# A change to a kernel

A Trainium2 kernel in Tile for eight cores. Each change is traced through the code before it is run; then its result is given, and at the end why.

## The inputs

From the reference program:

~~~python
kernel_name = 'mk_xattn_ffn_d1_seqx_r2_feb909'
~~~

The reference program's inputs, by name, type and shape, before any split over the cores:

~~~text
x: bfloat16 [8, 512, 512]
ctx_1024: bfloat16 [8, 120, 512]
L0_xattn_Wk: bfloat16 [512, 512]
L0_xattn_Wv: bfloat16 [512, 512]
L0_xattn_bv: bfloat16 [512]
L0_xattn_Wq: bfloat16 [512, 512]
L0_xattn_bq: bfloat16 [512]
L0_xattn_Wo: bfloat16 [512, 512]
L0_xattn_bo: bfloat16 [512]
L0_ffn_Wg: bfloat16 [512, 8]
L0_ffn_bg: bfloat16 [8]
L0_ffn_W1: bfloat16 [8, 512, 512]
L0_ffn_b1: bfloat16 [8, 512]
L0_ffn_W2: bfloat16 [8, 512, 512]
L0_ffn_b2: bfloat16 [8, 512]
~~~

## The kernel

This version passes the check below. Lines that stand in the diff are not repeated here, as marked.

~~~python
from concourse import mybir, bass
import concourse.tile as tile
from concourse.masks import make_identity, make_upper_triangular
from concourse.libnrt import get_dma_mask_from_physical, logical_to_physical_core_id, PhysicalAddress
AF = mybir.ActivationFunctionType
ALU = mybir.AluOpType
AX = mybir.AxisListType
BF = mybir.dt.bfloat16
F16 = mybir.dt.float16
F32 = mybir.dt.float32
# ... lines 11 to 17 stand in the diff
    return {"x": (B, None, None), "ctx_1024": (B, None, None)}
def kp_view(t):
    return t.rearrange("(k p) n -> p k n", p=128)
def fl(a):
    return a.rearrange("p a b -> p (a b)")
def kernel(tc, ins, outs):
    nc = tc.nc
    with (
        tc.sbuf_pool(name="const", bufs=1) as cp,
        tc.sbuf_pool(name="wts", bufs=1) as wp,
        tc.sbuf_pool(name="act", bufs=1) as ap,
        tc.sbuf_pool(name="tmp", bufs=2) as tp,
        tc.tile_pool(name="psum", bufs=2, space=bass.MemoryType.PSUM) as pp,
    ):
        body(tc, nc, ins, outs, cp, wp, ap, tp, pp)
def body(tc, nc, ins, outs, cp, wp, ap, tp, pp):
    out = outs[0]
    PE, DVE, ACT, POOL = nc.tensor, nc.vector, nc.scalar, nc.gpsimd
    names = {"n": 0}
    def ps(tag, dt=F32, shape=(128, 2, 512)):
        names["n"] += 1
        return pp.tile(list(shape), dt, name=f"u{tag}{names['n']}", tag=tag)
    def psT(tag):
        return ps(tag, BF, (128, 4, 512))
# ... lines 42 to 48 stand in the diff
    b1 = cp.tile([128, 8, 512], BF, name="b1")
    b2 = cp.tile([8, 512], BF, name="b2")
# ... lines 51 to 64 stand in the diff
            PE.matmul(dst[:, 0:w], lhsT=ones[:, 0:128], rhs=ones[:, 0:w], start=True, stop=True)
    with tc.sbuf_pool(name="attn", bufs=1) as aa, tc.manual_schedule():
        x = aa.tile([128, 4, 512], BF, name="x")
        xv = kp_view(ins["x"][0])
        for g in range(2):
            nc.sync.dma_start(out=x[:, 2 * g:2 * g + 2], in_=xv[:, 2 * g:2 * g + 2])
        ctx = aa.tile([S, 512], BF, name="ctx")
        nc.scalar.dma_start(out=ctx[:], in_=ins["ctx_1024"][0])
        nc.scalar.dma_start(out=wg[:], in_=kp_view(ins["L0_ffn_Wg"]))
# ... lines 74 to 119 stand in the diff
        ctxT = aa.tile([128, 4, S], BF, name="ctxT")
# ... lines 121 to 153 stand in the diff
                for dc in range(4):
                    PE.matmul(p[:, ec, 0:S], lhsT=WT[:, dc, ec * 128:(ec + 1) * 128], rhs=ctxT[:, dc], start=(dc == 0), stop=(dc == 3))
            return p
# ... lines 157 to 255 stand in the diff
        nb2 = ap.tile([128, 4], F32, name="nb2")
        sd2 = ap.tile([128, 4], F32, name="sd2")
        za = ap.tile([128, 4, 8], F32, name="za")
        z = ap.tile([128, 4, 8], F32, name="z")
# ... lines 260 to 310 stand in the diff
    ps, psT, K, ireg, xn2, P, W1, W2, b1, b2, ident, ones, x2, oh, ohT, mp, xp, warm = (
        L[k] for k in "ps psT K ireg xn2 P W1 W2 b1 b2 ident ones x2 oh ohT mp xp warm".split())
    def load(engine, n):
        _, v = nc.values_load_multi_w_load_instructions(ireg[0:1, 0:n], engines=[engine], skip_runtime_bounds_check_because=SAFE)
        return v
    def shapes(eng, specs):
        one = K[eng.engine, 1]
        specs = [[tuple(K[eng.engine, v] if isinstance(v, int) and v > 0 else v for v in d) for d in s] for s in specs]
        specs = [s + [(one, one)] * (4 - len(s)) for s in specs]
        hs = [eng.shape_register(i) for i in range(len(specs))]
        for i in range(0, len(specs), 4):
            eng.move_shape(hs[i:i + 4], specs[i:i + 4])
        return hs
# ... lines 324 to 347 stand in the diff
    def copies(e):
        if e >= 8:
            return
        xds[e] = []
        for g in range(2):
            d = xp.tile([128, 2, 2, 512], BF, name="xd")
# ... lines 354 to 362 stand in the diff
    PT = mp.tile([128, 4, 512], BF, name="PT")
    pt = psT("b")
    for s in range(4):
        for t in range(4):
            PE.transpose(pt[:, s, t * 128:(t + 1) * 128], P[:, t, s * 128:(s + 1) * 128], ident[:])
    po = ps("b", BF, (128, 4, 128))
    for t in range(4):
        PE.transpose(po[0:8, t], oh[:, t], ident[:])
    copies(2)
    copies(3)
    hT = mp.tile([128, 8, 4, 512], BF, name="hT")
    for e in range(8):
        if e == 0:
            ACT.copy(ohT[:], po[0:8])
            DVE.tensor_copy(fl(PT[:, 0:2]), fl(pt[:, 0:2]))
        if e == 1:
            DVE.tensor_copy(fl(PT[:, 2:4]), fl(pt[:, 2:4]))
        if e >= 2:
            copies(e + 2)
        for g in range(2):
            p = ps("ab"[g] if e >= 6 else "b")
            for i in range(2):
                o = p[:, i].shape_from_register(sh_pe[e])
                ic = 2 * g + i
# ... lines 387 to 416 stand in the diff
                t = 2 * g + i
# ... lines 418 to 424 stand in the diff
    pieces = [(h, g) for h in range(2) for g in range(2)]
    with tc.collective(replica_groups=[list(range(8))], shared_outs=[every[:]], sems=4) as cc:
        for arm in tc.SwitchCoreId([ET.Pool, ET.SP], n=256):
            node = int(arm) // 128
            rank = arm.logical % 8
            base = arm.logical - rank
            root = logical_to_physical_core_id(base, node)
            if rank == 0:
                tot = sum(get_dma_mask_from_physical(logical_to_physical_core_id(base + r, node), root).bit_count() for r in range(1, 8))
                cc.wait_entry_barrier(synchronizes=[every[:]])
                for i, (h, g) in enumerate(pieces):
                    ks = slice(2 * g, 2 * g + 2)
                    nc.sync.dma_start(out=outv[:, 0, h, ks], in_=y[:, h, ks])
                    cc.wait_inc(cc.sems[i], tot, acquire=[every[:, :, h, ks]])
                    for k in range(2 * g, 2 * g + 2):
                        nc.sync.dma_start(out=outv[:, 1:8, h, k], in_=every[:, 1:8, h, k])
            else:
                dst = PhysicalAddress.from_phys(root, node_id=node)
                mask = get_dma_mask_from_physical(arm.pa.phys, root)
                for i, (h, g) in enumerate(pieces):
                    ks = slice(2 * g, 2 * g + 2)
                    cc.remote_dma(every[:, rank, h, ks], y[:, h, ks], remote_sem=cc.sems[i], pid=dst.pnc, routing_id=dst.rid, dma_engine_mask=mask)
~~~

## The check

Each version is built for the chip and then run in the instruction-level simulator with its race detector on. The run must end, and the outputs must be finite and agree with the reference within bounds. A version can fail by a data race, a semaphore race, a deadlock, NaN or inf, wrong values, a read of memory that it has not written, or a refusal by the build. The simulator fills memory that was never written with NaN and refuses most reads of bytes that still belong to an earlier tile. Tile gives a tile its slot at its first write; tiles of one tag take their slots in the order in which the code first writes them, while other ready work may be reordered; a deadlock over slots is found when the kernel is built.

## Change 1, to the kernel above

~~~diff
--- before.py
+++ after.py
@@ -11,7 +11,7 @@
 I32 = mybir.dt.int32
 ET = mybir.EngineType
 S = 120
-JP = 1024
+JP = 1536
 SAFE = "counts and prefix sums of a one-hot matrix over 512 tokens, clamped where they are written"
 def input_shard_spec():
     B = ("core_a", "core_b", "hbm")
@@ -42,7 +42,7 @@
     x2 = ap.tile([128, 4, 512], F32, name="x2")
     xn2 = ap.tile([128, 4, 512], BF, name="xn2")
     P = ap.tile([128, 4, 512], BF, name="P")
-    rows = cp.tile([12, 128], BF, name="rows")
+    rows = cp.tile([8, 128], BF, name="rows")
     wg = cp.tile([128, 4, 8], BF, name="wg")
     bg = cp.tile([128, 8], BF, name="bg")
     bo = cp.tile([1, 512], BF, name="bo")
@@ -51,14 +51,12 @@
     ohT = cp.tile([8, 4, 128], BF, name="ohT")
     W1 = wp.tile([128, 8, 4, 512], BF, name="W1", tag="W1")
     W2 = wp.tile([128, 8, 2, 4, 256], BF, name="W2")
-    ireg = ap.tile([1, 24], I32, name="ireg")
+    ireg = ap.tile([1, 32], I32, name="ireg")
     ident = cp.tile([128, 128], BF, name="ident")
     ones = cp.tile([128, 512], BF, name="ones")
     iota = cp.tile([128, 512], F16, name="iota")
     rev = cp.tile([128, 8], F32, name="rev")
     ut = cp.tile([128, 128], BF, name="ut")
-    off = cp.tile([128, 9], F32, name="off")
-    z8 = cp.tile([128, 8], F32, name="z8")
     scr = cp.tile([128, 1], F32, name="scr")
     def warm(dst, n, w=512):
         for _ in range(n):
@@ -74,46 +72,45 @@
         W = {}
         for n in ["Wk", "Wq", "Wv", "Wo"]:
             W[n] = aa.tile([128, 4, 512], BF, name="w_" + n)
-            nc.sync.dma_start(out=W[n][:], in_=kp_view(ins["L0_xattn_" + n]))
+            if n == "Wq":
+                nc.sync.dma_start(out=W[n][:], in_=kp_view(ins["L0_xattn_" + n]))
+            else:
+                nc.sync.dma_start_transpose(out=W[n][:], in_=ins["L0_xattn_" + n][:, :])
+        WkT, WvT, WoT = W["Wk"], W["Wv"], W["Wo"]
         DVE.memset(ones[:], 1.0)
         make_identity(nc, ident[:])
-        for i, n in enumerate(["xattn_bq", "xattn_bv", "xattn_bo"]):
+        for i, n in enumerate(["xattn_bq", "xattn_bv"]):
             POOL.dma_start(out=rows[4 * i:4 * i + 4], in_=ins["L0_" + n].rearrange("(c p) -> c p", p=128))
-        DVE.memset(off[:, 0:1], 0.0)
-        DVE.memset(z8[:], 0.0)
+        ab = cp.tile([128, 5, 2], BF, name="ab")
+        epsb = cp.tile([128, 1], F32, name="epsb")
+        DVE.memset(epsb[:], 1e-5)
         DVE.memset(scr[:], 0.0)
-        DVE.memset(b1[:], 0.0)
-        POOL.dma_start(out=b1[0:1], in_=ins["L0_ffn_b1"].rearrange("(a e) n -> a e n", a=1))
+        DVE.memset(ab[:], 0.0)
+        DVE.memset(ab[:, 0, 0:1], 1.0)
         POOL.dma_start(out=bo[:], in_=ins["L0_xattn_bo"].rearrange("(a n) -> a n", a=1))
         POOL.dma_start(out=bg[:], in_=ins["L0_ffn_bg"].rearrange("(a n) -> a n", a=1).broadcast_to([128, 8]))
         POOL.dma_start(out=b2[:], in_=ins["L0_ffn_b2"][:, :])
         make_upper_triangular(nc, ut[:], diag=False)
         POOL.iota(rev[:], [[-1, 8]], base=8, channel_multiplier=0, allow_small_or_imprecise_dtypes=True)
         POOL.iota(iota[:], [[1, 512]], base=0, channel_multiplier=0, allow_small_or_imprecise_dtypes=True)
+        POOL.memset(b1[:], 0.0)
+        POOL.dma_start(out=b1[0:1], in_=ins["L0_ffn_b1"].rearrange("(a e) n -> a e n", a=1))
         for e in range(8):
             nc.sync.dma_start(out=W1[:, e], in_=kp_view(ins["L0_ffn_W1"][e]))
         for h in range(2):
             for e in range(8):
                 nc.sync.dma_start(out=W2[:, e, h], in_=kp_view(ins["L0_ffn_W2"][e])[:, :, 256 * h:256 * h + 256])
         K = {}
-        for eng, vals in [(PE, (1,)), (DVE, (1, 2, 512, 1024)), (ACT, (1, 2, 512, 1024))]:
+        for eng, vals in [(PE, (1,)), (DVE, (1, 2, 512, 1024, JP)), (ACT, (1, 2, 512, 1024, JP))]:
             for v in vals:
                 K[eng.engine, v] = eng.to_reg(v)
-        epsb = cp.tile([128, 1], F32, name="epsb")
-        DVE.memset(epsb[:], 1e-5)
         ACT.preload_act_table_set("natural_log_exp_and_others")
         lnv = ap.tile([128, 4], F32, name="lnv")
         def rstd(dst, var, q):
             ACT.activation(lnv[:, q], var, AF.Ln, bias=epsb[:], scale=1.0)
             ACT.activation(dst[:, q], lnv[:, q], AF.Exp, scale=-0.5)
-        def transposes(p, src):
-            for r in range(4):
-                for c in range(4):
-                    PE.transpose(p[:, c, r * 128:(r + 1) * 128], src[:, r, c * 128:(c + 1) * 128], ident[:])
-        def evac2(d, p):
-            DVE.tensor_copy(fl(d[:, 0:2]), fl(p[:, 0:2]))
-            ACT.copy(fl(d[:, 2:4]), fl(p[:, 2:4]))
-        warm(ps("a")[:, 0], 8)
+        wa = ps("a")
+        warm(wa[:, 0], 5)
         pt = ps("b", BF, (128, 4, 128))
         for c in range(4):
             PE.transpose(pt[:, c, 0:S], ctx[:, c * 128:(c + 1) * 128], ident[0:S, 0:S])
@@ -121,33 +118,40 @@
         ACT.copy(ctxT[:], pt[:, :, 0:S])
         mv1 = ap.tile([128, 4, 2], F32, name="mv1")
         r1 = ap.tile([128, 4], F32, name="r1")
-        nb1 = ap.tile([128, 4], F32, name="nb1")
         for t in range(4):
             st = tp.tile([128, 6], F32, name="st")
             DVE.bn_stats(st[:], x[:, t])
             DVE.bn_aggr(mv1[:, t], st[:])
-        rstd(r1, mv1[:, :, 1], slice(0, 4))
-        DVE.scalar_tensor_tensor(nb1[:], mv1[:, :, 0], -1.0, r1[:], op0=ALU.mult, op1=ALU.mult)
         pxT = psT("b")
-        transposes(pxT, x)
+        for r in range(4):
+            for c in range(4):
+                PE.transpose(pxT[:, c, r * 128:(r + 1) * 128], x[:, r, c * 128:(c + 1) * 128], ident[:])
         xT = aa.tile([128, 4, 512], BF, name="xT")
         ACT.copy(fl(xT[:, 0:2]), fl(pxT[:, 0:2]))
+        rstd(r1, mv1[:, :, 1], slice(0, 4))
         ACT.copy(fl(xT[:, 2:4]), fl(pxT[:, 2:4]))
-        xn = aa.tile([128, 4, 512], BF, name="xn")
-        for t in range(2):
-            DVE.tensor_scalar(xn[:, t], x[:, t], mv1[:, t, 0:1], r1[:, t:t + 1], op0=ALU.subtract, op1=ALU.mult)
-        for t in range(2, 4):
-            ACT.activation(xn[:, t], x[:, t], AF.Identity, bias=nb1[:, t:t + 1], scale=r1[:, t:t + 1])
-        pw = psT("a")
-        transposes(pw, W["Wk"])
-        WkT = aa.tile([128, 4, 512], BF, name="WkT")
-        evac2(WkT, pw)
+        stat = ap.tile([128, 4, 2], BF, name="stat")
+        DVE.tensor_scalar_mul(stat[:, :, 0], mv1[:, :, 0], -1.0)
+        DVE.scalar_tensor_tensor(stat[:, :, 1], mv1[:, :, 1], 1e-5, r1[:], op0=ALU.add, op1=ALU.mult)
+        isq = 1.0 / (512.0 ** 0.5)
+        r1s = ap.tile([128, 4], F32, name="r1s")
+        DVE.tensor_scalar_mul(r1s[:], r1[:], isq)
         pr = ps("b", BF, (128, 4, 128))
-        PE.transpose(pr[:, 0, 0:12], rows[:], ident[0:12, 0:12])
-        colb = cp.tile([128, 12], F32, name="colb")
-        DVE.tensor_copy(colb[:], pr[:, 0, 0:12])
-        colbb = cp.tile([128, 12], BF, name="colbb")
-        DVE.tensor_copy(colbb[:], pr[:, 0, 0:12])
+        PE.transpose(pr[:, 0, 0:8], rows[0:8], ident[0:8, 0:8])
+        colb = cp.tile([128, 8], F32, name="colb")
+        DVE.tensor_copy(colb[:], pr[:, 0, 0:8])
+        DVE.tensor_copy(ab[:, 1:5, 1], pr[:, 0, 0:4])
+        pcs = ps("a")
+        for dc in range(4):
+            PE.matmul(pcs[:, 0, 0:8], lhsT=ones[:, 0:128], rhs=wg[:, dc], start=(dc == 0), stop=(dc == 3))
+        cs = cp.tile([128, 8], F32, name="cs")
+        DVE.tensor_copy(cs[:], pcs[:, 0, 0:8])
+        warm(pcs[:, 1], 1)
+        statT = ap.tile([2, 4, 128], BF, name="statT")
+        pst = ps("b", BF, (128, 4, 128))
+        for t in range(4):
+            PE.transpose(pst[0:2, t], stat[:, t], ident[:])
+        DVE.tensor_copy(statT[:], pst[0:2])
         def proj(WT, tag):
             p = ps(tag, F32, (128, 4, 128))
             for ec in range(4):
@@ -157,99 +161,81 @@
         pk = proj(WkT, "a")
         kpT = aa.tile([128, 4, S], BF, name="kpT")
         DVE.tensor_copy(kpT[:], pk[:, :, 0:S])
-        pxn = psT("b")
-        transposes(pxn, xn)
-        xnT = aa.tile([128, 4, 512], BF, name="xnT")
-        evac2(xnT, pxn)
         pA = ps("a", F32, (128, 2, 4, 128))
+        warm(fl(pA[:, 1]), 3, 384)
         for dc in range(4):
             for ec in range(4):
                 PE.matmul(pA[:, 0, dc, 0:S], lhsT=W["Wq"][:, ec, dc * 128:(dc + 1) * 128], rhs=kpT[:, ec], start=(ec == 0), stop=(ec == 3))
-        for ec in range(4):
-            PE.matmul(pA[0:1, 1, 0, 0:S], lhsT=colbb[:, ec:ec + 1], rhs=kpT[:, ec], start=(ec == 0), stop=(ec == 3))
         A = aa.tile([128, 4, S], BF, name="A")
         DVE.tensor_copy(A[:], pA[:, 0, :, 0:S])
-        crow = aa.tile([1, S], BF, name="crow")
-        ACT.copy(crow[:], pA[0:1, 1, 0, 0:S])
-        isq = 1.0 / (512.0 ** 0.5)
-        pwv = psT("b")
-        transposes(pwv, W["Wv"])
-        psc = ps("a", F32, (128, 2, 4, 128))
+        for ec in range(4):
+            PE.matmul(pA[0:2, 1, 0, 0:S], lhsT=ab[:, 1 + ec], rhs=kpT[:, ec], start=(ec == 0), stop=False)
+        psc = ps("b", F32, (128, 2, 4, 128))
+        warm(psc[:, 1, 3], 6, 128)
+        for dc in range(4):
+            PE.matmul(pA[0:2, 1, 0, 0:S], lhsT=ab[:, 0], rhs=A[:, dc], start=False, stop=(dc == 3))
+        crow = aa.tile([2, S], BF, name="crow")
+        DVE.tensor_copy(crow[:], pA[0:2, 1, 0, 0:S])
         for t in range(4):
             o = psc[:, t // 2, t % 2, 0:S]
             for dc in range(4):
-                PE.matmul(o, lhsT=xnT[:, dc, t * 128:(t + 1) * 128], rhs=A[:, dc], start=(dc == 0), stop=False)
-            PE.matmul(o, lhsT=ones[0:1, 0:128], rhs=crow[:], start=False, stop=True)
-        WvT = aa.tile([128, 4, 512], BF, name="WvT")
-        ACT.copy(fl(WvT[:, 2:4]), fl(pwv[:, 2:4]))
+                PE.matmul(o, lhsT=xT[:, dc, t * 128:(t + 1) * 128], rhs=A[:, dc], start=(dc == 0), stop=False)
+            PE.matmul(o, lhsT=statT[:, t], rhs=crow[:], start=False, stop=True)
         mx = ap.tile([128, 4], F32, name="mx")
         nmx = ap.tile([128, 4], F32, name="nmx")
         sm = ap.tile([128, 4], F32, name="sm")
         rs = ap.tile([128, 4], F32, name="rs")
         pbf = aa.tile([128, 4, 120], F32, name="pbf")
         pb = aa.tile([128, 4, 128], BF, name="pb")
+        pv = proj(WvT, "a")
+        vpT = aa.tile([128, 4, S], BF, name="vpT")
         for g in range(2):
             gs = slice(2 * g, 2 * g + 2)
             DVE.tensor_reduce(mx[:, gs], psc[:, g, 0:2, 0:S], axis=AX.X, op=ALU.max)
-            DVE.tensor_scalar_mul(nmx[:, gs], mx[:, gs], -isq)
+            DVE.scalar_tensor_tensor(nmx[:, gs], mx[:, gs], -1.0, r1s[:, gs], op0=ALU.mult, op1=ALU.mult)
             for t in range(2 * g, 2 * g + 2):
-                ACT.activation(pbf[:, t], psc[:, g, t % 2, 0:S], AF.Exp, bias=nmx[:, t:t + 1], scale=isq, accum_out=sm[:, t:t + 1])
-            if g == 0:
-                DVE.tensor_copy(fl(WvT[:, 0:2]), fl(pwv[:, 0:2]))
-        pv = proj(WvT, "b")
+                ACT.activation(pbf[:, t], psc[:, g, t % 2, 0:S], AF.Exp, bias=nmx[:, t:t + 1], scale=r1s[:, t:t + 1], accum_out=sm[:, t:t + 1])
+        DVE.tensor_tensor(vpT[:], pv[:, :, 0:S], colb[:, 4:8].unsqueeze(2).to_broadcast([128, 4, S]), op=ALU.add)
         for g in range(2):
             gs = slice(2 * g, 2 * g + 2)
             DVE.reciprocal(rs[:, gs], sm[:, gs])
             for t in range(2 * g, 2 * g + 2):
                 DVE.tensor_scalar(pb[:, t, 0:S], pbf[:, t], rs[:, t:t + 1], None, op0=ALU.mult)
-        vpT = aa.tile([128, 4, S], BF, name="vpT")
-        DVE.tensor_tensor(vpT[:], pv[:, :, 0:S], colb[:, 4:8].unsqueeze(2).to_broadcast([128, 4, S]), op=ALU.add)
-        pT = ps("a", BF, (128, 4, 128))
-        for t in range(4):
-            PE.transpose(pT[0:S, t, :], pb[:, t, 0:S], ident[:])
-        pbT = aa.tile([S, 4, 128], BF, name="pbT")
-        ACT.copy(pbT[:], pT[0:S])
-        pwo = psT("b")
-        transposes(pwo, W["Wo"])
-        WoT = aa.tile([128, 4, 512], BF, name="WoT")
-        evac2(WoT, pwo)
-        pU = ps("b", F32, (128, 4, 128))
-        for ec in range(4):
-            for hc in range(4):
-                PE.matmul(pU[:, ec, 0:8], lhsT=W["Wo"][:, hc, ec * 128:(ec + 1) * 128], rhs=wg[:, hc], start=(hc == 0), stop=(hc == 3))
-        for hc in range(4):
-            PE.matmul(pU[0:1, 0, 8:16], lhsT=colbb[:, 8 + hc:9 + hc], rhs=wg[:, hc], start=(hc == 0), stop=(hc == 3))
-        for dc in range(4):
-            PE.matmul(pU[:, 1, 8:16], lhsT=ones[:, 0:128], rhs=wg[:, dc], start=(dc == 0), stop=(dc == 3))
-        U = aa.tile([128, 4, 8], BF, name="U")
-        ACT.copy(U[:], pU[:, :, 0:8])
-        boWg = aa.tile([1, 8], BF, name="boWg")
-        ACT.copy(boWg[:], pU[0:1, 0, 8:16])
-        cs = cp.tile([128, 8], F32, name="cs")
-        DVE.tensor_copy(cs[:], pU[:, 1, 8:16])
         pvo = ps("b", F32, (128, 2, 512))
+        warm(pvo[:, 1], 2)
         for ec in range(4):
             PE.matmul(pvo[0:S, 0], lhsT=vpT[:, ec], rhs=WoT[:, ec], start=(ec == 0), stop=False)
         PE.matmul(pvo[0:S, 0], lhsT=ones[0:1, 0:S], rhs=bo[:], start=False, stop=True)
-        for ec in range(4):
-            PE.matmul(pvo[0:S, 1, 0:8], lhsT=vpT[:, ec], rhs=U[:, ec], start=(ec == 0), stop=False)
-        PE.matmul(pvo[0:S, 1, 0:8], lhsT=ones[0:1, 0:S], rhs=boWg[:], start=False, stop=True)
+        pT = ps("a", BF, (128, 4, 128))
+        for t in range(4):
+            PE.transpose(pT[0:S, t, :], pb[:, t, 0:S], ident[:])
+        pbT = aa.tile([S, 4, 128], BF, name="pbT")
         vo = aa.tile([S, 520], BF, name="vo")
-        DVE.tensor_copy(vo[:, 0:256], pvo[0:S, 0, 0:256])
-        ACT.copy(vo[:, 256:512], pvo[0:S, 0, 256:512])
-        ACT.copy(vo[:, 512:520], pvo[0:S, 1, 0:8])
+        ACT.copy(pbT[:], pT[0:S])
+        DVE.tensor_copy(vo[:, 0:512], pvo[0:S, 0])
+        pvT = ps("b", F32, (128, 4, 128))
+        for hc in range(4):
+            for ec in range(4):
+                PE.matmul(pvT[:, hc, 0:S], lhsT=WoT[:, ec, hc * 128:(hc + 1) * 128], rhs=vpT[:, ec], start=(ec == 0), stop=False)
+            PE.matmul(pvT[:, hc, 0:S], lhsT=bo[:, hc * 128:(hc + 1) * 128], rhs=ones[0:1, 0:S], start=False, stop=True)
+        voT = aa.tile([128, 4, S], BF, name="voT")
+        ACT.copy(voT[:], pvT[:, :, 0:S])
         px = [ps("a"), ps("a")]
         for t in range(4):
             PE.matmul(px[t // 2][:, t % 2], lhsT=ident[:], rhs=x[:, t], start=True, stop=False)
         for t in range(4):
             PE.matmul(px[t // 2][:, t % 2], lhsT=pbT[:, t], rhs=vo[:, 0:512], start=False, stop=True)
         pz = ps("b", F32, (128, 2, 512))
+        for hc in range(4):
+            PE.matmul(pz[0:S, 1, 0:8], lhsT=voT[:, hc], rhs=wg[:, hc], start=(hc == 0), stop=(hc == 3))
+        ACT.copy(vo[:, 512:520], pz[0:S, 1, 0:8])
+        ppz = ps("b", F32, (128, 2, 512))
+        warm(ppz[:, 1], 2)
         for t in range(4):
             o = pz[:, 0, 8 * t:8 * t + 8]
             for dc in range(4):
                 PE.matmul(o, lhsT=xT[:, dc, t * 128:(t + 1) * 128], rhs=wg[:, dc], start=(dc == 0), stop=False)
             PE.matmul(o, lhsT=pbT[:, t], rhs=vo[:, 512:520], start=False, stop=True)
-        ppz = ps("b", F32, (128, 2, 512))
         warm(ppz[:, 1], 14)
         mv2 = ap.tile([128, 4, 2], F32, name="mv2")
         r2 = ap.tile([128, 4], F32, name="r2")
@@ -260,51 +246,75 @@
         gm = ap.tile([128, 4], F32, name="gm")
         gi = ap.tile([128, 4], F32, name="gi")
         oh = ap.tile([128, 4, 8], BF, name="oh")
-        for t in range(5):
-            if t < 4:
-                st = tp.tile([128, 6], F32, name="st")
-                DVE.bn_stats(st[:], px[t // 2][:, t % 2])
-                DVE.bn_aggr(mv2[:, t], st[:])
-                q = slice(t, t + 1)
-                rstd(r2, mv2[:, t, 1:2], q)
-                DVE.scalar_tensor_tensor(nb2[:, q], mv2[:, t, 0:1], -1.0, r2[:, q], op0=ALU.mult, op1=ALU.mult)
-                ACT.activation(xn2[:, t], px[t // 2][:, t % 2], AF.Identity, bias=nb2[:, q], scale=r2[:, q])
-                DVE.scalar_tensor_tensor(sd2[:, q], mv2[:, t, 1:2], 1e-5, r2[:, q], op0=ALU.add, op1=ALU.mult)
+        lt = ap.tile([128, 4, 8], BF, name="lt")
+        def bn(t):
+            st = tp.tile([128, 6], F32, name="st")
+            DVE.bn_stats(st[:], px[t // 2][:, t % 2])
+            return st
+        def pair_stats(g):
+            gs = slice(2 * g, 2 * g + 2)
+            sts = [bn(2 * g), bn(2 * g + 1)]
+            for i in range(2):
+                DVE.bn_aggr(mv2[:, 2 * g + i], sts[i][:])
+            rstd(r2, mv2[:, gs, 1], gs)
+        def pair_gate(g):
+            gs = slice(2 * g, 2 * g + 2)
+            ts = range(2 * g, 2 * g + 2)
+            DVE.scalar_tensor_tensor(nb2[:, gs], mv2[:, gs, 0], -1.0, r2[:, gs], op0=ALU.mult, op1=ALU.mult)
+            DVE.scalar_tensor_tensor(sd2[:, gs], mv2[:, gs, 1], 1e-5, r2[:, gs], op0=ALU.add, op1=ALU.mult)
+            for t in ts:
+                ACT.activation(xn2[:, t], px[g][:, t % 2], AF.Identity, bias=nb2[:, t:t + 1], scale=r2[:, t:t + 1])
+            for t in ts:
                 DVE.scalar_tensor_tensor(za[:, t], cs[:], mv2[:, t, 0:1], pz[:, 0, 8 * t:8 * t + 8], op0=ALU.mult, op1=ALU.subtract)
-                DVE.scalar_tensor_tensor(z[:, t], bg[:], sd2[:, q], za[:, t], op0=ALU.mult, op1=ALU.subtract)
-            if t > 0:
-                u = t - 1
-                q = slice(u, u + 1)
-                DVE.tensor_reduce(gm[:, q], z[:, u], axis=AX.X, op=ALU.max)
-                DVE.scalar_tensor_tensor(za[:, u], z[:, u], gm[:, q], rev[:], op0=ALU.is_equal, op1=ALU.mult)
-                DVE.tensor_reduce(gi[:, q], za[:, u], axis=AX.X, op=ALU.max)
-                DVE.tensor_scalar(oh[:, u], rev[:], gi[:, q], None, op0=ALU.is_equal)
+            for t in ts:
+                DVE.scalar_tensor_tensor(z[:, t], bg[:], sd2[:, t:t + 1], za[:, t], op0=ALU.mult, op1=ALU.subtract)
+            for t in ts:
+                DVE.tensor_reduce(gm[:, t:t + 1], z[:, t], axis=AX.X, op=ALU.max)
+            for t in ts:
+                DVE.scalar_tensor_tensor(za[:, t], z[:, t], gm[:, t:t + 1], rev[:], op0=ALU.is_equal, op1=ALU.mult)
+            for t in ts:
+                DVE.tensor_reduce(gi[:, t:t + 1], za[:, t], axis=AX.X, op=ALU.max)
+            for t in ts:
+                DVE.tensor_scalar(oh[:, t], rev[:], gi[:, t:t + 1], None, op0=ALU.is_equal)
+            for t in ts:
+                DVE.tensor_scalar(lt[:, t], rev[:], gi[:, t:t + 1], None, op0=ALU.is_lt)
+        pair_stats(0)
+        pair_stats(1)
+        pair_gate(0)
+        pair_gate(1)
         for g in range(2):
             ACT.copy(fl(x2[:, 2 * g:2 * g + 2]), fl(px[g][:]))
         ACT.activation(scr[:], scr[:], AF.Gelu)
         pfx = ppz[:, 0, 0:32].rearrange("p (t e) -> p t e", e=8)
-        pn = ppz[:, 0, 32:40]
-        for t in range(4):
-            PE.matmul(pn, lhsT=ones[:, 0:128], rhs=oh[:, t], start=(t == 0), stop=(t == 3))
-        PE.matmul(ppz[:, 0, 0:32], lhsT=ut[:], rhs=oh[:].rearrange("p t e -> p (t e)"), start=True, stop=False)
-        for t in range(3):
-            PE.matmul(pfx[:, t + 1:4], lhsT=ones[:, 0:128], rhs=oh[:, t:t + 1].to_broadcast([128, 3 - t, 8]), start=False, stop=(t == 2))
-        DVE.tensor_tensor_scan(off[:, 1:9], z8[:], pn, 0.0, op0=ALU.add, op1=ALU.add)
+        pn = ppz[0:1, 0, 32:40]
+        pof = ppz[0:1, 0, 40:48]
+        for t in range(4):
+            PE.matmul(pfx[:, 0:4], lhsT=ones[:, 0:128], rhs=lt[:, t:t + 1].to_broadcast([128, 4, 8]), start=(t == 0), stop=False)
+            if t < 3:
+                PE.matmul(pfx[:, t + 1:4], lhsT=ones[:, 0:128], rhs=oh[:, t:t + 1].to_broadcast([128, 3 - t, 8]), start=False, stop=False)
+        PE.matmul(ppz[:, 0, 0:32], lhsT=ut[:], rhs=oh[:].rearrange("p t e -> p (t e)"), start=False, stop=True)
+        for t in range(4):
+            PE.matmul(pn, lhsT=ones[:, 0:1], rhs=oh[:, t], start=(t == 0), stop=(t == 3))
+        for t in range(4):
+            PE.matmul(pof, lhsT=ones[:, 0:1], rhs=lt[:, t], start=(t == 0), stop=(t == 3))
         t3 = ap.tile([128, 4, 8], F32, name="t3")
-        DVE.tensor_tensor(t3[:], pfx, off[:, 0:8].unsqueeze(1).to_broadcast([128, 4, 8]), op=ALU.add)
-        DVE.tensor_tensor(t3[:], t3[:], oh[:], op=ALU.mult)
+        DVE.tensor_tensor(t3[:], pfx, oh[:], op=ALU.mult)
         slot = ap.tile([128, 4], F32, name="slot")
         DVE.tensor_reduce(slot[:], t3[:], axis=AX.X, op=ALU.add)
         for t in range(4):
             DVE.tensor_scalar(P[:, t], iota[:], slot[:, t:t + 1], None, op0=ALU.is_equal)
-        DVE.tensor_scalar(ireg[:, 0:8], ppz[0:1, 0, 32:40], 1.0, None, op0=ALU.max)
-        DVE.tensor_scalar(ireg[:, 8:16], off[0:1, 0:8], 511.0, None, op0=ALU.min)
-        st0 = ap.tile([1, 8], F32, name="st0")
-        DVE.tensor_scalar(st0[:], off[0:1, 0:8], 512.0, None, op0=ALU.add)
-        DVE.scalar_tensor_tensor(ireg[:, 16:24], ppz[0:1, 0, 32:40], 0.5, st0[:], op0=ALU.is_gt, op1=ALU.mult)
+        DVE.tensor_scalar(ireg[:, 0:8], pn, 1.0, None, op0=ALU.max)
+        DVE.tensor_scalar(ireg[:, 8:16], pof, 511.0, None, op0=ALU.min)
+        for base, lo in [(512.0, 16), (1024.0, 24)]:
+            st0 = ap.tile([1, 8], F32, name=f"st{lo}")
+            DVE.tensor_scalar(st0[:], pof, base, None, op0=ALU.add)
+            DVE.scalar_tensor_tensor(ireg[:, lo:lo + 8], pn, 0.5, st0[:], op0=ALU.is_gt, op1=ALU.mult)
     with tc.sbuf_pool(name="moe", bufs=1) as mp, tc.sbuf_pool(name="xd", bufs=8) as xp:
+        y = ap.tile([128, 2, 4, 256], BF, name="y")
         with tc.manual_schedule():
-            y = moe(tc, nc, locals())
+            M = moe(tc, nc, locals())
+        with tc.manual_schedule(engines={ET.PE}):
+            layer2(tc, nc, locals(), M)
         gather(tc, nc, out, wp, y)
 def moe(tc, nc, L):
     PE, DVE, ACT = L["PE"], L["DVE"], L["ACT"]
@@ -324,24 +334,29 @@
     v = load(ET.PE, 8)
     sh_pe = shapes(PE, [[(1, n)] for n in v])
     v = load(ET.DVE, 24)
-    spec = []
-    for e in range(0, 8, 2):
-        spec += [[(1, v[e]), (v[8 + e], 2), (512, 2)], [(1, v[e]), (512, 2), (1024, 2)]]
-    for e in range(8):
-        spec += [[(1, v[e]), (0, 2), (512, 2)], [(1, v[e]), (v[16 + e], 2), (JP, 2)]]
-    sh_d = shapes(DVE, spec)
-    v = load(ET.Activation, 16)
-    spec = []
-    for e in range(1, 8, 2):
-        spec += [[(1, v[e]), (v[8 + e], 2), (512, 2)], [(1, v[e]), (512, 2), (1024, 2)]]
-    for e in range(8):
-        spec += [[(1, v[e]), (512, 2)]]
-    sh_a = shapes(ACT, spec)
+    cp_in, cp_out, cm_in, cm_out, gl = {}, {}, {}, {}, {}
+    def shapes_of(eng, v, st, odd):
+        spec = []
+        for e in range(odd, 8, 2):
+            spec += [[(1, v[e]), (v[8 + e], 2), (512, 2)], [(1, v[e]), (512, 2), (1024, 2)]]
+        for e in range(odd, 8, 2):
+            spec += [[(1, v[e]), (0, 2), (512, 2)], [(1, v[e]), (v[st + e], 2), (JP, 2)]]
+        if eng is ACT:
+            spec += [[(1, v[e]), (512, 2)] for e in range(8)]
+        hs = shapes(eng, spec)
+        for i, e in enumerate(range(odd, 8, 2)):
+            cp_in[e], cp_out[e] = hs[2 * i:2 * i + 2]
+            cm_in[e], cm_out[e] = hs[8 + 2 * i:10 + 2 * i]
+        for i, h in enumerate(hs[16:]):
+            gl[i] = h
+    shapes_of(DVE, v, 16, 0)
+    v = load(ET.Activation, 32)
+    shapes_of(ACT, v, 24, 1)
     xps = []
     for g in range(2):
         p = ps("a")
-        for c in range(2):
-            for t in range(4):
+        for t in range(4):
+            for c in range(2):
                 PE.matmul(p[:, c], lhsT=xn2[:, t, (2 * g + c) * 128:(2 * g + c + 1) * 128], rhs=P[:, t], start=(t == 0), stop=(t == 3))
         xps.append(p)
     xds = {}
@@ -354,9 +369,9 @@
             src = fl(xps[g][:]).unsqueeze(1).to_broadcast([128, 2, 1024])
             dst = d[:].rearrange("p c j n -> p (c j n)")
             if e % 2 == 0:
-                DVE.tensor_copy(dst.shape_from_register(sh_d[e + 1]), src.shape_from_register(sh_d[e]))
+                DVE.tensor_copy(dst.shape_from_register(cp_out[e]), src.shape_from_register(cp_in[e]))
             else:
-                ACT.activation(dst.shape_from_register(sh_a[e]), src.shape_from_register(sh_a[e - 1]), AF.Copy)
+                ACT.activation(dst.shape_from_register(cp_out[e]), src.shape_from_register(cp_in[e]), AF.Copy)
             xds[e].append(d)
     copies(0)
     copies(1)
@@ -387,30 +402,42 @@
                 PE.matmul(o, lhsT=b1[:, e, ic * 128:(ic + 1) * 128], rhs=ones[:, 0:512].shape_from_register(sh_pe[e]), start=True, stop=False)
                 for dc in range(4):
                     PE.matmul(o, lhsT=W1[:, e, dc, ic * 128:(ic + 1) * 128], rhs=xds[e][dc // 2][:, dc % 2, 1].shape_from_register(sh_pe[e]), start=False, stop=(dc == 3))
-            ACT.activation(fl(hT[:, e, 2 * g:2 * g + 2]).shape_from_register(sh_a[8 + e]), fl(p[:]).shape_from_register(sh_a[8 + e]), AF.Gelu)
-    y = L["ap"].tile([128, 2, 4, 256], BF, name="y")
+            ACT.activation(fl(hT[:, e, 2 * g:2 * g + 2]).shape_from_register(gl[e]), fl(p[:]).shape_from_register(gl[e]), AF.Gelu)
+    return dict(sh_pe=sh_pe, cm_in=cm_in, cm_out=cm_out, hT=hT, PT=PT)
+def layer2(tc, nc, L, M):
+    PE, DVE, ACT = L["PE"], L["DVE"], L["ACT"]
+    ps, W2, b2, ident, x2, ohT, mp, warm = (L[k] for k in "ps W2 b2 ident x2 ohT mp warm".split())
+    sh_pe, cm_in, cm_out, hT, PT = (M[k] for k in "sh_pe cm_in cm_out hT PT".split())
+    y = L["y"]
+    ysT, made = [], [[], []]
     for h in range(2):
-        ysT = mp.tile([128, 2, JP], BF, name=f"ysT{h}")
-        for e in range(8):
-            p = ps("ab"[e % 2])
-            for c in range(2):
-                o = p[:, c].shape_from_register(sh_pe[e])
-                for ic in range(4):
-                    PE.matmul(o, lhsT=W2[:, e, h, ic, c * 128:(c + 1) * 128], rhs=hT[:, e, ic].shape_from_register(sh_pe[e]), start=(ic == 0), stop=(ic == 3))
-            DVE.tensor_copy(fl(ysT[:]).shape_from_register(sh_d[9 + 2 * e]), fl(p[:]).unsqueeze(1).to_broadcast([128, 2, 1024]).shape_from_register(sh_d[8 + 2 * e]))
+        ysT.append(mp.tile([128, 2, JP], BF, name=f"ysT{h}"))
+    def expert(h, e):
+        p = ps("ab"[e % 2])
+        for c in range(2):
+            o = p[:, c].shape_from_register(sh_pe[e])
+            for ic in range(4):
+                PE.matmul(o, lhsT=W2[:, e, h, ic, c * 128:(c + 1) * 128], rhs=hT[:, e, ic].shape_from_register(sh_pe[e]), start=(ic == 0), stop=(ic == 3))
+        src = fl(p[:])
+        if e % 2 == 0:
+            i = DVE.tensor_copy(ysT[h][:, :, 512:JP].shape_from_register(cm_out[e]), src.unsqueeze(1).to_broadcast([128, 2, 1024]).shape_from_register(cm_in[e]))
+        else:
+            i = ACT.activation(fl(ysT[h][:]).shape_from_register(cm_out[e]), src.unsqueeze(1).to_broadcast([128, 3, 1024]).shape_from_register(cm_in[e]), AF.Copy)
+        for j in made[h]:
+            tc.declare_no_dep(i.ins, j.ins, reason="they write columns of different experts, and junk of their own engine that nothing reads")
+        made[h].append(i)
+    def half(h):
         ys = mp.tile([128, 4, 256], BF, name=f"ys{h}")
         pt = ps("a", BF, (128, 4, 256))
+        pc = [ps("b"), ps("a")]
         for s in range(4):
             for c in range(2):
-                PE.transpose(pt[:, s, c * 128:(c + 1) * 128], ysT[:, c, 512 + s * 128:512 + (s + 1) * 128], ident[:])
-        for g in range(2):
-            ACT.copy(fl(ys[:, 2 * g:2 * g + 2]), fl(pt[:, 2 * g:2 * g + 2]))
-        pc = []
-        for g in range(2):
-            p = ps("ba"[g])
-            pc.append(p)
+                PE.transpose(pt[:, s, c * 128:(c + 1) * 128], ysT[h][:, c, 1024 + s * 128:1024 + (s + 1) * 128], ident[:])
+        for g in range(2):
             for i in range(2):
-                PE.matmul(p[:, i, 0:256], lhsT=ohT[:, 2 * g + i], rhs=b2[:, 256 * h:256 * h + 256], start=True, stop=False)
+                PE.matmul(pc[g][:, i, 0:256], lhsT=ohT[:, 2 * g + i], rhs=b2[:, 256 * h:256 * h + 256], start=True, stop=False)
+        DVE.tensor_copy(fl(ys[:, 0:2]), fl(pt[:, 0:2]))
+        ACT.copy(fl(ys[:, 2:4]), fl(pt[:, 2:4]))
         for g in range(2):
             p = pc[g]
             for i in range(2):
@@ -418,7 +445,10 @@
                 for s in range(4):
                     PE.matmul(p[:, i, 0:256], lhsT=PT[:, s, t * 128:(t + 1) * 128], rhs=ys[:, s], start=False, stop=(s == 3))
             DVE.tensor_tensor(y[:, h, 2 * g:2 * g + 2], p[:, :, 0:256], x2[:, 2 * g:2 * g + 2, 256 * h:256 * h + 256], op=ALU.add)
-    return y
+    for h in range(2):
+        for e in range(8):
+            expert(h, e)
+        half(h)
 def gather(tc, nc, out, wp, y):
     every = wp.tile([128, 8, 2, 4, 256], BF, name="every", tag="W1")
     outv = out.rearrange("r (k p) (h n) -> p r h k n", p=128, h=2)
~~~

### Trace

1. Inventory, in diff order.
 - `JP` 1024→1536; `rows` 12→8 partitions; `ireg` 24→32; `off`, `z8` gone.
 - `Wk`, `Wv`, `Wo` arrive by `dma_start_transpose` on sync; `ab` is added and `epsb` moved earlier; the `b1` fill moves to POOL.
 - K gains `JP`; PE weight transposes, `xn`, `xnT`, `nb1` go.
 - Scores use raw `xT` plus the rank-2 term `statT`/`crow`; `cs` moves early.
 - `voT`/`pvT` replace `U`/`boWg`; gating runs in pairs with a new `lt`; offsets come from PE (`pn`, `pof`).
 - Shape lists are split by parity; layer 2 is its own function with only PE scheduled manually, and `declare_no_dep` between the `ysT` writers.

2. Transposed weights. Formerly `p[:, c, r*128...]` held `src[:, r, c*128...]` transposed, so WT[p, c, j] = W[j, 128c+p]. The new out tile is [128,4,512] and the input [512,512]; column chunk c goes to block c if the transpose fills the tile in (c p) order. All three are on `nc.sync`, so one stream; the Trainium skill requires a 2-byte dtype, an SBUF destination and a partition count that is a multiple of 16, all met. The Trainium skill does not say how this call reads a 3-D output; the equal element count and the later indexing agree with the natural reading.

3. Score algebra. `ab[:,0]` = (1,0) and `ab[:,1+ec]` = (0,bq chunk), so `pA[0:2,1,0]` has row 0 = column sum of A and row 1 = bq·k. `statT` rows are −mean and (var+eps)·r1 = sd. Then psc = xA − mean·sum(A) + sd·c. Scaling by `r1s` gives the normalized score over sqrt(512), and `nmx` = −mx·r1s matches. Who writes `ab[:,1:5,1]`? `DVE.tensor_copy(ab[:, 1:5, 1], pr[:, 0, 0:4])`, before PE's use and after the memset. `epsb` is set before `rstd`.

4. Does the open accumulation in `pA[0:2,1,0]` survive? Its first matmul has start=True; the warm into `pA[:,1]` came earlier. Between its halves PE warms only `psc`, another tile. The `A` copy reads bank 0, not bank 1. The group is intact. `psc` banks hold t=0,1 and t=2,3 in sequence, each group closed before the next start.

5. PSUM slots, two per tag, two banks per slot.
 - Tag a: wa, pcs, pk, pA, pv, pT, px0, px1. pk takes wa's slot; pA takes pcs's after the `cs` copy; pv takes pk's after `kpT`; pT takes pA's after `crow`; px0 takes pv's after `vpT`; px1 takes pT's after `pbT`.
 - Tag b: pt, pxT, pr, pst, psc, pvo, pvT, pz, ppz. At worst pst waits for both `xT` copies, and the ACT `rstd` between them needs only DVE `mv1`. pvT waits for the Exps, which precede `pb` and pT. pz waits for the `vo` copy, ppz for `voT`.
 No reader of an old tile sits behind the PE write that waits for it, so no cycle.

6. Gate columns. voT is (vp·WoT+bo) transposed; `lhsT=voT[:, hc]`, `rhs=wg[:, hc]` give [120,8], copied to `vo[:,512:520]` before `pz[:,0]` reads it. That read is on PE with `pz` bank 0 as target, while the ACT copy reads bank 1. `cs` is a column sum of `wg`, unchanged.

7. Offsets. rev = 8−e and gi = 8−chosen, so `is_lt` marks e > chosen; its sum over tokens is the exclusive prefix. At t=0 the start covers all 32 columns of `pfx`; later matmuls add, and `ut` closes. `pn` and `pof` start in the same bank afterwards, when pfx is complete, so clearing bits harms nothing. `t3 = pfx*oh` has one PSUM input, and so have the `ireg` operations: `st0` is in SBUF.

8. Pair gating. `st` has two slots: `bn(0)`, `bn(1)` fill them, `bn_aggr` frees them, then the second pair reuses them. `nb2`, `sd2`, `r2` are written before use.

9. Shape indices. Each engine has four experts: cp at 0..7, cm at 8..15; ACT adds gl at 16..23. DVE's `hs[16:]` is empty. ACT loads 32 values and uses 24 shape registers; DVE already used 24 shapes. The printed lines state no register limit, so 32 loaded values on ACT remains a small build risk. K holds 1536 on both engines.

10. `ysT` columns. DVE base is 512 (`ysT[h][:, :, 512:JP]`), with step off+512: junk at 512..512+n−1, data at 1024+off. ACT base 0, step off+1024: junk at 0..n−1, data at 1024+off. The c step is 1536. With e=0, n=512, off=0: junk 512..1023, data 1024..1535, in bounds. With count 0: n=1, step 0, so only one junk column is written. Experts' data are disjoint and tile 1024..1535, all of which the transposes read. Static counts agree: 2·1024 on DVE, 2·1536 = 3·1024 on ACT.

11. Is the reader still ordered after every writer? `tc.declare_no_dep(i.ins, j.ins, ...)` names only writer pairs; the PE transpose reads the tile and is in no such pair. If the tracker forgot an earlier writer once a later one covered its range, e=6 on DVE could be missed, because the wait chain between writers is gone. No printed line shows such forgetting. Same-engine junk overlaps occur only on DVE or only on ACT, whose queues the Trainium skill describes as strict FIFO; the overlapping bytes are never read.

12. Layer-2 slots. Tag a ends e4, e6, pt, pc1; tag b ends e5, e7, pc0. pt waits for e4's evacuation, pc1 for e6's, pc0 for e5's; these precede. For h=1, e0 takes pt's slot after the `ys` copies, which PE already needs for the combining matmuls. PE order is fixed, the others free, and no wait closes a loop. pc's two accumulations lie in separate banks.

13. Names and space. `y` is made in `body` before `locals()`; `mp`, `ohT`, `warm` are there too. `ysT` grows 4 KiB in all; the moe phase is about 64 + 21 + 14 + 52 + 32 ≈ 185 KiB, well under 208.

14. Weighing. Arithmetic, slots and indices close. The riskiest new access is the pair of unordered DVE and ACT writes to `ysT`, closed by the disjoint bases in `ysT[h][:, :, 512:JP]` against `fl(ysT[h][:])`. Residual doubts are the tracker's memory of undeclared readers and the register count. The forecast is a pass; a data race at `ysT` would be the next likeliest result.

Verdict before the run: it passes the check (chance of passing: 75 in 100).

### Result

The version failed with a data race.

~~~text
concourse.bass_interp.WorkerRaceCondition: Worker process crashed during simulation: 1 (exit code 1), 2 (exit code 1), 3 (exit code 1), 4 (exit code 1), 5 (exit code 1), 6 (exit code 1), 7 (exit code 1), 8 (exit code 1)
Worker 1 raised bass_rust.RaceCondition: Single-core race (core 0)
WRITE(ysT0_1026) without proper synchronization with prior op WRITE(ysT0_1026) which is DVE instruction #98, but this WRITE is only synchronized with DVE instructions through #97.
Prior Instruction I-1037 : DVE TensorCopy wait:S[PE_88]>=419 out=[dt.bfloat16@ysT0_1026_set+512:[[3072, 128], [1536, 2], [1, 1024]]$shape9] in=[dt.float32@ua38_1028_set:[[1024, 128], [0, 2], [1, 1024]]$shape8]  update:S[DVE_88]++1 layer=timed_kernel
Current Instruction I-1057 : DVE TensorCopy wait:S[PE_88]>=435 out=[dt.bfloat16@ysT0_1026_set+512:[[3072, 128], [1536, 2], [1, 1024]]$shape11] in=[dt.float32@ua40_1048_set:[[1024, 128], [0, 2], [1, 1024]]$shape10]  update:S[DVE_88]++1 layer=timed_kernel
Prior Instruction Traceback:
File "kernel.py", line 32, in kernel
body(tc, nc, ins, outs, cp, wp, ap, tp, pp)
File "kernel.py", line 317, in body
layer2(tc, nc, locals(), M)
File "kernel.py", line 450, in layer2
expert(h, e)
File "kernel.py", line 423, in expert
i = DVE.tensor_copy(ysT[h][:, :, 512:JP].shape_from_register(cm_out[e]), src.unsqueeze(1).to_broadcast([128, 2, 1024]).shape_from_register(cm_in[e]))
Current Instruction Traceback:
File "kernel.py", line 32, in kernel
body(tc, nc, ins, outs, cp, wp, ap, tp, pp)
File "kernel.py",
~~~

## Trying a fix

The message names two DVE copies into `ysT0`, out `$shape9` and `$shape11`. `cm_out[e]` is `hs[9 + 2 * i]`, so these are experts 0 and 2. Both start at column 512, and both write column 512 as junk, since every count is at least 1. Expert 2 waits only for `PE_88` >= 435, while the prior copy is DVE #98 and only #97 is covered. Queue order alone does not satisfy the detector. The loop `for j in made[h]:` waives the dependency on every earlier writer, same-engine ones included. ACT's odd experts share junk from column 0, in both halves. A repair can keep same-engine pairs ordered and waive only DVE against ACT, whose bytes are disjoint. Experts enter `made[h]` in order, so a stride selects the opposite parity. The message is cut in its second traceback.

~~~diff
--- before.py
+++ after.py
@@ -424,5 +424,5 @@
         else:
             i = ACT.activation(fl(ysT[h][:]).shape_from_register(cm_out[e]), src.unsqueeze(1).to_broadcast([128, 3, 1024]).shape_from_register(cm_in[e]), AF.Copy)
-        for j in made[h]:
+        for j in made[h][1 - e % 2::2]:
             tc.declare_no_dep(i.ins, j.ins, reason="they write columns of different experts, and junk of their own engine that nothing reads")
         made[h].append(i)
~~~

Same-engine writers keep Tile's dependency, which the original kernel's all-DVE writers of overlapping junk also had when it passed. Across engines junk is 0..511 against 512..1023, and data ranges are disjoint, so the waiver stays sound. The main risk is the tracker: if an ACT write over the whole static tile hides the earlier DVE writer, waiving it leaves that writer, or the transposes, unordered. A fault hidden later in layer 2 is also possible. A pass is likelier. Chance of passing: 68 in 100.

The patched version passed the check.

The run confirms that with same-engine pairs kept in order and only DVE against ACT waived, no race remains in the check; it was not run on a chip. The tracker risk in the forecast did not show. The patch cures the fault. It gives up the freedom between same-engine copies. For experts e and e+4 there was none to give up, since their shared PSUM slot already orders them. One line mends both engines and both halves; the ACT pairs were not tested alone.

## Why change 1 failed

The deciding rule comes from the message: DVE queue position does not order two overlapping writes for the detector. No indirect wait helped either. Experts 0 and 2 use two different slots of PSUM tag "a", so expert 2's matmuls need not wait for expert 0's evacuation. Before the change, all these copies were on DVE with every dependency kept.

On a chip these bytes do no harm: the transposes read only 1024 to 1535, and the data blocks there are disjoint (not run). ACT's overlap at column 0 was likely next.

The trace in hindsight. Step 11 failed. It saw the overlap and closed it with "Same-engine junk overlaps occur only on DVE or only on ACT, whose queues the Trainium skill describes as strict FIFO; the overlapping bytes are never read." It assumed that FIFO issue counts as order for the detector and that unread bytes are exempt. The Trainium skill's page "VectorE: DVE Perf Modes" says the flush between operations is a start-to-start gap, not a data-visibility fence. The check asks whether accesses to the same memory are ordered, not whether the bytes are later read.

Step 10 had already put every DVE junk block at 512, and step 5's method, applied in step 12 to experts 0 and 2, would have shown separate slots. Step 14 then credited the disjoint DVE and ACT bases, which settle only the cross-engine pairs. Step 11's other doubt, a forgotten earlier writer, did not show in the patched version. The recounts of slots, shapes and the 4 KiB growth hold.

To carry over. When a change removes tracked dependencies between writers, intersect the full write ranges of each pair, scratch columns and same-engine pairs included. Any overlap between DVE or ACT writers needs a remaining wait, direct or indirect (as through a reused slot), or an explicit drain; DVE queue order and unread bytes did not satisfy this detector.
